# Moving the first block's group normalisation for the later halves from the vector engine to the scalar engine, with the semaphores around it reworked

A Trainium2 kernel in raw Bass, reviewed for correctness before it was run.

## The reference

~~~python
import numpy as np
import jax
import jax.numpy as jnp
def _softmax(x, axis=-1):
    return jax.nn.softmax(x, axis=axis)
def _gelu(x):
    return jax.nn.gelu(x, approximate=True)
def _silu(x):
    return jax.nn.silu(x)
def _sigmoid(x):
    return jax.nn.sigmoid(x)
def _layernorm(x, axis=-1, eps=1e-05):
    m = jnp.mean(x, axis=axis, keepdims=True)
    v = jnp.var(x, axis=axis, keepdims=True)
    return (x - m) / jnp.sqrt(v + eps)
def _scatter_add(tgt, idx, src, axis=0):
    return tgt.at[idx].add(src)
def _segment_sum(src, seg, n):
    return jax.ops.segment_sum(src, seg, n)
kernel_name = 'mk_conv_preact_d2_conv_nchw32_r2_99e93e'
def setup_inputs(seed: int=0):
    np.random.seed(seed)
    _w = jnp.asarray
    def _rec_inputs():
        import jax
        import jax.numpy as jnp
        _gk = jax.random.key(seed)
        x = -0.000125 + 0.9999 * jax.random.normal(jax.random.fold_in(_gk, 1), (16, 32, 128, 128), jnp.float32)
        return x
    x = _rec_inputs()
    def _L0_conv_setup():
        import jax, jax.numpy as jnp
        import numpy as np
        STRIDE = 1
        PADDING = 1
        key = jax.random.key(seed)
        k1, k2 = jax.random.split(key)
        x = jax.random.normal(k1, (16, 32, 128, 128), dtype=jnp.float32)
        weight = jax.random.normal(k2, (32, 32, 3, 3), dtype=jnp.float32) * 0.05
        threshold = jnp.array([0.04], dtype=jnp.float32)
        return {'x': x, 'weight': weight, 'threshold': threshold}
    _L0_conv_all = _L0_conv_setup()
    _L0_conv_in = {k: v for k, v in _L0_conv_all.items() if k in ('weight', 'threshold')}
    del _L0_conv_all
    def _L1_conv_setup():
        import jax, jax.numpy as jnp
        import numpy as np
        BS, CIN, COUT, H, W, K = (16, 32, 32, 112, 112, 5)
        key = jax.random.key(seed)
        k1, k2 = jax.random.split(key)
        img = jax.random.normal(k1, (BS, CIN, H, W), dtype=jnp.float32)
        kernel = jax.random.uniform(k2, (COUT, CIN, K, K), dtype=jnp.float32, minval=-0.1, maxval=0.1)
        bias = jnp.zeros((COUT,), dtype=jnp.float32)
        return {'img': img, 'kernel': kernel, 'bias': bias}
    _L1_conv_all = _L1_conv_setup()
    _L1_conv_in = {k: v for k, v in _L1_conv_all.items() if k in ('kernel', 'bias')}
    del _L1_conv_all
    return {'x': x, 'L0_conv_weight': _L0_conv_in['weight'], 'L0_conv_threshold': _L0_conv_in['threshold'], 'L1_conv_kernel': _L1_conv_in['kernel'], 'L1_conv_bias': _L1_conv_in['bias']}
def reference(x, L0_conv_weight, L0_conv_threshold, L1_conv_kernel, L1_conv_bias):
    import jax
    import jax.numpy as jnp
    def _L0_conv_ref(x, weight, threshold):
        import jax, jax.numpy as jnp
        import numpy as np
        STRIDE = 1
        PADDING = 1
        out_c = weight.shape[0]
        thr = jnp.maximum(threshold, 0.0)
        score = jnp.sum(jnp.abs(weight), axis=0) / float(out_c)
        mask = (score - thr > 0.0).astype(weight.dtype)
        ratio = jnp.sum(mask) / mask.size
        mask0 = (score > 0.0).astype(weight.dtype)
        mask = jnp.where(ratio <= 0.01, mask0, mask)
        w_masked = weight * mask[None, :, :, :]
        out = jax.lax.conv_general_dilated(x, w_masked, window_strides=(STRIDE, STRIDE), padding=((PADDING, PADDING), (PADDING, PADDING)), dimension_numbers=('NCHW', 'OIHW', 'NCHW'))
        return out
    def _L1_conv_ref(img, kernel, bias):
        import jax, jax.numpy as jnp
        import numpy as np
        BS, CIN, COUT, H, W, K = (16, 32, 32, 112, 112, 5)
        out_c, in_c, k, _ = kernel.shape
        bs, _, h, w = img.shape
        new_h, new_w = (h + k - 1, w + k - 1)
        pad = (k - 1) // 2
        pimg = jnp.pad(img, ((0, 0), (0, 0), (pad, pad), (pad, pad)))
        kc = k // 2
        idx = np.arange(k)
        kny = (k - 1 - idx - kc) % new_h
        knx = (k - 1 - idx - kc) % new_w
        pkernel = jnp.zeros((out_c, in_c, new_h, new_w), img.dtype)
        pkernel = pkernel.at[:, :, kny[:, None], knx[None, :]].set(kernel)
        X = jnp.fft.fft2(pimg)
        Kf = jnp.fft.fft2(pkernel)
        Y = jnp.einsum('bihw,oihw->bohw', X, Kf)
        y = jnp.fft.ifft2(Y).real
        return y[:, :, pad:new_h - pad, pad:new_w - pad] + bias[None, :, None, None]
    def _gn(v, G=16, eps=1e-05):
        B_, C_, H_, W_ = v.shape
        g = v.reshape(B_, G, C_ // G, H_, W_)
        m = jnp.mean(g, axis=(2, 3, 4), keepdims=True)
        s = jnp.var(g, axis=(2, 3, 4), keepdims=True)
        return ((g - m) / jnp.sqrt(s + eps)).reshape(v.shape)
    def _ln_c(v, eps=1e-06):
        m = jnp.mean(v, axis=1, keepdims=True)
        s = jnp.var(v, axis=1, keepdims=True)
        return (v - m) / jnp.sqrt(s + eps)
    def _ln_t(v, eps=1e-05):
        m = jnp.mean(v, axis=-1, keepdims=True)
        s = jnp.var(v, axis=-1, keepdims=True)
        return (v - m) / jnp.sqrt(s + eps)
    def _to_tokens(v):
        B_, C_, H_, W_ = v.shape
        return v.reshape(B_, C_, H_ * W_).transpose(0, 2, 1)
    def _from_tokens(t, like):
        B_, C_, H_, W_ = like.shape
        return t.transpose(0, 2, 1).reshape(B_, C_, H_, W_)
    x = x + _L0_conv_ref(_gn(x), L0_conv_weight, L0_conv_threshold)
    x = x + _L1_conv_ref(_gn(x), L1_conv_kernel, L1_conv_bias)
    return x
_drawn_inputs = setup_inputs
def setup_inputs(seed=0):
    import zlib
    import numpy as np
    out = dict(_drawn_inputs(seed))
    spreads = {'L1_conv_bias': (0.0, 0.1)}
    factors = {}
    for name, (base, spread) in spreads.items():
        noise = np.random.default_rng([zlib.crc32(name.encode()), seed]).standard_normal(out[name].shape)
        drawn = base * np.exp(spread * noise) if base else spread * noise
        out[name] = jnp.asarray(drawn.astype(out[name].dtype))
    for name, factor in factors.items():
        out[name] = (out[name] * factor).astype(out[name].dtype)
    return out
~~~

## The kernel before

This version passed the check below.

~~~python
from contextlib import ExitStack
import concourse.bass as bass
import concourse.mybir as mybir
F32 = mybir.dt.float32
F16 = mybir.dt.float16
U32 = mybir.dt.uint32
ALU = mybir.AluOpType
ACT = mybir.ActivationFunctionType
AX = mybir.AxisListType
C = 32
Q = 4
P = Q * C
K3, K5 = 3, 5
GROUP = 2
EPS = 1e-5
BANKS = 4
LAG = 3
ALONE = 8
T3, T5 = K3 * K3, K5 * K5
X3_BANK, X5_BANK = 0, 4
X_SLOTS, MID_SLOTS = 2, 5
XB_SLOTS, MB_SLOTS = 6, 3
PIECES = 2
PIX = 2.0 ** 7
WTOP = 2.0 ** 14
def two_blocks(nc, x, w3_dram, thr_dram, w5_dram, bias_dram, mix_dram, out):
    N, _, H, W = x.shape
    HALVES = 2 * N
    STEPS = HALVES + LAG
    PITCH = W + 4
    A = H // (2 * Q * Q)
    R3, R5 = A * Q + K3 - 1, A * Q + K5 - 1
    with ExitStack() as ctx:
        def sbuf(name, shape, dt=F32):
            return ctx.enter_context(nc.sbuf_tensor(name, shape, dt))
        def sem(name):
            return ctx.enter_context(nc.semaphore(name))
        mv_dram = nc.dram_tensor("mv_scratch", (N, P, 2, 2), F32, kind="Internal").ap()
        x_bands = sbuf("x_bands", [P, XB_SLOTS, R3, W])
        mid_bands = sbuf("mid_bands", [P, MB_SLOTS, R5, W])
        x_own = sbuf("x_own", [P, X_SLOTS, BANKS, A * W])
        mid = sbuf("mid", [P, MID_SLOTS, BANKS, A * W])
        conv_out = sbuf("conv_out", [P, BANKS, A * W])
        x3_hi = sbuf("x3_hi", [P, R3, PITCH], F16)
        x3_lo = sbuf("x3_lo", [P, R3, PITCH], F16)
        x5_hi = sbuf("x5_hi", [P, R5, PITCH], F16)
        x5_lo = sbuf("x5_lo", [P, R5, PITCH], F16)
        mix = sbuf("mix", [P, P])
        bn_in = sbuf("bn_in", [P, 2, 2, BANKS, 6])
        bn_out = sbuf("bn_out", [P, 2, BANKS, 6])
        mv = sbuf("mv", [P, 2, 2])
        every_mv = sbuf("every_mv", [P, P, 2, 2])
        deviation = sbuf("deviation", [P, P])
        product = sbuf("product", [P, 2, P])
        sums = sbuf("sums", [P, 2, 2])
        gmean = sbuf("gmean", [P, 2])
        spread = sbuf("spread", [P, 1])
        gvar = sbuf("gvar", [P, 2])
        root = sbuf("root", [P, 2])
        rinv = sbuf("rinv", [P, 2])
        newton = sbuf("newton", [P, 2])
        gscale = sbuf("gscale", [P, 2])
        nbias = sbuf("nbias", [P, 2])
        zeros = sbuf("zeros", [P, 2 * W])
        w3 = sbuf("w3", [P, T3, C])
        w5 = sbuf("w5", [P, T5, C])
        w3n = sbuf("w3n", [P, T3, C])
        s3_hi = sbuf("s3_hi", [P, T3, C], F16)
        s3_lo = sbuf("s3_lo", [P, T3, C], F16)
        s5_hi = sbuf("s5_hi", [P, T5, C], F16)
        s5_lo = sbuf("s5_lo", [P, T5, C], F16)
        thr = sbuf("thr", [P, 1])
        bias = sbuf("bias", [P, 1])
        ones = sbuf("ones", [P, P])
        across = sbuf("across", [P, C])
        turned = sbuf("turned", [P, C])
        total = sbuf("total", [P, 2])
        warm = sbuf("warm", [P, A * W], F16)
        score = sbuf("score", [P, T3])
        mask = sbuf("mask", [P, T3])
        mask0 = sbuf("mask0", [P, T3])
        small = sbuf("small", [P, 8])
        bound = sbuf("bound", [P, 2])
        power = sbuf("power", [P, 2])
        wfac = sbuf("wfac", [P, 2])
        unscale = sbuf("unscale", [P, 2])
        psum = ctx.enter_context(nc.psum_tensor("psum", [P, 8, A * W], F32))
        w3_loaded = sem("w3_loaded")
        w_loaded = sem("w_loaded")
        w5_bounded = sem("w5_bounded")
        wchain = sem("wchain")
        ones_set = sem("ones_set")
        warm_set = sem("warm_set")
        zeroed = sem("zeroed")
        w5_split = sem("w5_split")
        x_bands_in = [sem(f"x_bands_in{n}") for n in range(XB_SLOTS)]
        mid_bands_in = [sem(f"mid_bands_in{n}") for n in range(MB_SLOTS)]
        x_own_in = [sem(f"x_own_in{n}") for n in range(X_SLOTS)]
        out_stored = [sem(f"out_stored{n}") for n in range(MID_SLOTS)]
        x3_hi_go = sem("x3_hi_go")
        x3_lo_go = sem("x3_lo_go")
        bank3_go = sem("bank3_go")
        x5_hi_go = sem("x5_hi_go")
        x5_lo_go = sem("x5_lo_go")
        w3_go = sem("w3_go")
        mean_go = sem("mean_go")
        var_go = sem("var_go")
        c3_whole = sem("c3_whole")
        a5_whole = sem("a5_whole")
        b5_begun = sem("b5_begun")
        b5_whole = sem("b5_whole")
        mean_mixed = sem("mean_mixed")
        var_mixed = sem("var_mixed")
        mv_ready = sem("mv_ready")
        mv_out = sem("mv_out")
        mv_in = sem("mv_in")
        mix_loaded = sem("mix_loaded")
        mid1_moved = sem("mid1_moved")
        hi3_done = sem("hi3_done")
        hi5_done = sem("hi5_done")
        act_scaled = sem("act_scaled")
        scale_known = sem("scale_known")
        zeros_set = sem("zeros_set")
        conv5_out = sem("conv5_out")
        root_ready = sem("root_ready")
        norm1 = sem("norm1")
        norm2 = sem("norm2")
        scaled = sem("scaled")
        mid_made = sem("mid_made")
        bn_x = sem("bn_x")
        bn_mid = sem("bn_mid")
        var_ready = sem("var_ready")
        gstep = sem("gstep")
        out_added = sem("out_added")
        late_out = sem("late_out")
        late_added = sem("late_added")
        def has3(s):
            return 0 <= s < HALVES
        def has5(s):
            return LAG <= s < HALVES + LAG
        def exchanged(s):
            if s == 2:
                return [("x", 2)]
            if not (3 <= s < HALVES and s % 2):
                return []
            return [("mid", s // 2)] + ([("x", (s + 3) // 2)] if (s + 3) // 2 < N else [])
        def exchange_number(s):
            return 1 if s == 2 else s // 2 + 1
        LATE = HALVES - LAG
        HALF_BANKS = BANKS // 2
        def added_before(k, b):
            return BANKS * min(k, LATE) + HALF_BANKS * max(k - LATE, 0) + b
        def column(kind):
            return slice(0, 1) if kind == "x" else slice(1, 2)
        ROOTS = [("x", 0), ("x", 1), ("mid", 0)] + [stat for t in range(HALVES) for stat in exchanged(t)]
        MOVES = Q * Q + 2
        ON_SCALAR = range(1, LAG + 1)
        CLEARED = 4 + XB_SLOTS + 2 * MB_SLOTS
        def quad(q):
            return slice(q * C, (q + 1) * C)
        def own_rows(image, r, j):
            return image.rearrange("c (r i m j) w -> r j c (i m) w", r=2, i=BANKS, j=Q)[r, j]
        def as_rows(t, j, slot, banks=slice(0, BANKS)):
            return t[quad(j), slot, banks, :].rearrange("p i (m w) -> p (i m) w", w=W)
        def band(r, i, halo):
            first = A * Q * (BANKS * r + i) - halo
            return max(first, 0), min(first + A * Q + 2 * halo, H), max(-first, 0)
        def pad_rows(r, halo):
            return (0, slice(0, halo)) if r == 0 else (Q - 1, slice(A * Q + halo, A * Q + 2 * halo))
        def piece(h, i, j):
            first = A * i - (1 if j >= 2 and i else 0)
            last = A * (i + 1) + (1 if j < 2 and i + 1 < BANKS else 0)
            top = 2 + j + A * (first - A * i)
            return (mid_bands[quad(i), h % MB_SLOTS, top:top + A * (last - first - 1) + 1:A, :],
                    as_rows(mid, j, h % MID_SLOTS)[:, first:last, :])
        block = ctx.enter_context(nc.Block())
        @block.sync
        def _(sp):
            def load_own(h):
                for j in range(Q):
                    sp.dma_start(as_rows(x_own, j, h % X_SLOTS), own_rows(x[h // 2], h % 2, j),
                                 ).then_inc(x_own_in[h % X_SLOTS], 16)
            def store_out(k, banks):
                for j in range(Q):
                    sp.dma_start(own_rows(out[k // 2], k % 2, j)[:, A * banks.start:A * banks.stop, :],
                                 as_rows(mid, j, k % MID_SLOTS, banks)).then_inc(out_stored[k % MID_SLOTS], 16)
            def load_bands(h):
                for i in range(Q):
                    y0, y1, at = band(h % 2, i, 1)
                    sp.dma_start(x_bands[quad(i), h % XB_SLOTS, at:at + y1 - y0, :], x[h // 2][:, y0:y1, :],
                                 ).then_inc(x_bands_in[h % XB_SLOTS], 16)
            def move_mid(h):
                sp.wait_ge(mid_made, PIECES * (h + 1))
                for i in range(Q):
                    for j in range(Q):
                        to, rows = piece(h, i, j)
                        sp.dma_start(to, rows).then_inc(mid_bands_in[h % MB_SLOTS], 16)
            def move_edges(n, source, to):
                sp.wait_ge(mid_made, PIECES * (2 * n + source + 1))
                for e in range(2):
                    if source < to:
                        sp.dma_start(mid_bands[quad(0), (2 * n + 1) % MB_SLOTS, e, :],
                                     mid[quad(2 + e), 2 * n % MID_SLOTS, BANKS - 1, (A - 1) * W:A * W],
                                     ).then_inc(mid_bands_in[(2 * n + 1) % MB_SLOTS], 16)
                    else:
                        sp.dma_start(mid_bands[quad(Q - 1), 2 * n % MB_SLOTS, 2 + A * Q + e, :],
                                     mid[quad(e), (2 * n + 1) % MID_SLOTS, 0, 0:W],
                                     ).then_inc(mid_bands_in[2 * n % MB_SLOTS], 16)
            for q in range(Q):
                sp.dma_start(w3[quad(q), :, :], w3_dram.rearrange("i a b o -> i (a b) o")).then_inc(w3_loaded, 16)
            sp.dma_start(thr[:, :], thr_dram.rearrange("(a o) -> a o", a=1).to_broadcast([P, 1])).then_inc(w3_loaded, 16)
            load_bands(0)
            load_bands(1)
            sp.dma_start(mix[:, :], mix_dram).then_inc(mix_loaded, 16)
            load_bands(2)
            load_bands(3)
            load_own(0)
            for q in range(Q):
                sp.dma_start(w5[quad(q), :, :], w5_dram.rearrange("i a b o -> i (a b) o")).then_inc(w_loaded, 16)
                sp.dma_start(bias[quad(q), :], bias_dram.rearrange("(o a) -> o a", a=1)).then_inc(w_loaded, 16)
            load_own(1)
            load_bands(4)
            move_mid(0)
            load_own(2)
            load_bands(5)
            move_edges(0, 1, 0)
            load_own(3)
            move_edges(0, 0, 1)
            load_bands(6)
            load_bands(7)
            move_mid(2)
            load_own(4)
            load_bands(8)
            for s in range(LAG, STEPS + 1):
                if has5(s - 1):
                    k = s - 1 - LAG
                    if k < LATE:
                        sp.wait_ge(out_added, BANKS * (k + 1))
                        store_out(k, slice(0, BANKS))
                    else:
                        sp.wait_ge(late_added, k - LATE + 1)
                        store_out(k, slice(HALF_BANKS, BANKS))
                        sp.wait_ge(out_added, added_before(k, HALF_BANKS))
                        store_out(k, slice(0, HALF_BANKS))
                if has3(s + XB_SLOTS):
                    sp.wait_ge(norm1, s + 2)
                    load_bands(s + XB_SLOTS)
                if has3(s):
                    if s % 2:
                        move_edges(s // 2, 1, 0)
                        move_edges(s // 2, 0, 1)
                    move_mid(s)
                    if has3(s + X_SLOTS):
                        load_own(s + X_SLOTS)
            for n in range(MID_SLOTS):
                sp.wait_ge(out_stored[n], 16 * Q * sum(1 if k < LATE else 2 for k in range(n, HALVES, MID_SLOTS)))
        @block.gpsimd
        def _(pool):
            for t in (x3_hi, x3_lo, x5_hi, x5_lo):
                nc.gpsimd.memset(t[:, :, 0:2], 0.0)
                nc.gpsimd.memset(t[:, :, PITCH - 2:PITCH], 0.0).then_inc(zeroed, 1)
            cleared = 4
            for n in range(XB_SLOTS):
                pool.wait_ge(zeroed, cleared)
                q, at = pad_rows(n % 2, 1)
                nc.gpsimd.memset(x_bands[quad(q), n, at, :], 0.0).then_inc(zeroed, 1)
                cleared += 1
            for n in range(MB_SLOTS):
                for r in range(2):
                    pool.wait_ge(zeroed, cleared)
                    q, at = pad_rows(r, 2)
                    nc.gpsimd.memset(mid_bands[quad(q), n, at, :], 0.0).then_inc(zeroed, 1)
                    cleared += 1
            pool.wait_ge(zeroed, CLEARED)
            pool.wait_ge(w5_bounded, 1)
            nc.gpsimd.tensor_scalar(w5[:, :, :], w5[:, :, :], wfac[:, 1:2], None, ALU.mult).then_inc(w5_split, 1)
            pool.wait_ge(w5_split, 1)
            nc.gpsimd.tensor_copy(s5_hi[:, :, :], w5[:, :, :]).then_inc(w5_split, 1)
            pool.wait_ge(w5_split, 2)
            nc.gpsimd.tensor_tensor(s5_lo[:, :, :], w5[:, :, :], s5_hi[:, :, :], ALU.subtract).then_inc(w5_split, 1)
            pool.wait_ge(mid_made, PIECES * 2)
            for i in range(Q):
                for j in range(Q):
                    to, rows = piece(1, i, j)
                    pool.dma_start(to, rows).then_inc(mid1_moved, 16)
            def add_out(k, b):
                pool.wait_ge(conv5_out, added_before(k, b + 1))
                m = mid[:, k % MID_SLOTS, b, :]
                nc.gpsimd.tensor_tensor(m, m, conv_out[:, b, :], ALU.add).then_inc(out_added, 1)
            for k in range(HALVES):
                for b in range(BANKS if k < LATE else HALF_BANKS):
                    add_out(k, b)
        @block.scalar
        def _(act):
            def take_root(stat):
                act.wait_ge(var_ready, ROOTS.index(stat) + 1)
                at = column(stat[0])
                nc.scalar.activation(root[:, at], gvar[:, at], ACT.Sqrt).then_inc(root_ready, 1)
            def high3(h):
                act.wait_ge(norm1, h + 1)
                if h:
                    act.wait_ge(c3_whole, h)
                nc.scalar.activation(x3_hi[:, :, 2:2 + W], x_bands[:, h % XB_SLOTS, :, :], ACT.Copy).then_inc(hi3_done, 1)
                act.drain().then_inc(x3_hi_go, 1)
            def high5(k):
                act.wait_ge(norm2, k + 1)
                if k:
                    act.wait_ge(b5_begun, k)
                nc.scalar.activation(x5_hi[:, :, 2:2 + W], mid_bands[:, k % MB_SLOTS, :, :], ACT.Copy).then_inc(hi5_done, 1)
            def scale_by(which, v):
                nonlocal by_scalar
                by_scalar += 1
                at = slice(which, which + 1)
                nc.scalar.activation(v, v, ACT.Identity, bias=nbias[:, at], scale=gscale[:, at]).then_inc(act_scaled, 1)
                act.wait_ge(act_scaled, by_scalar)
            def normalize3(h):
                act.wait_ge(scale_known, 1 if h < 2 else 2)
                act.wait_ge(x_bands_in[h % XB_SLOTS], 16 * Q * (h // XB_SLOTS + 1))
                act.wait_ge(bn_x, BANKS * (h + 1))
                scale_by(0, x_bands[:, h % XB_SLOTS, :, :])
                q, at = pad_rows(h % 2, 1)
                nc.scalar.activation(x_bands[quad(q), h % XB_SLOTS, at, :],
                                     zeros[quad(q), 0:W].rearrange("p (a w) -> p a w", w=W), ACT.Copy).then_inc(norm1, 1)
            def normalize5(k):
                n = k % MB_SLOTS
                act.wait_ge(scale_known, 3 + k // 2)
                act.wait_ge(mid_bands_in[n], 16 * (MOVES * (k // MB_SLOTS + 1) - (Q * Q if n == 1 else 0)))
                if k == 1:
                    act.wait_ge(mid1_moved, 16 * Q * Q)
                scale_by(1, mid_bands[:, n, :, :])
                q, at = pad_rows(k % 2, 2)
                nc.scalar.activation(mid_bands[quad(q), n, at, :],
                                     zeros[quad(q), :].rearrange("p (a w) -> p a w", w=W), ACT.Copy).then_inc(norm2, 1)
            def take_conv5(k, b):
                act.wait_ge(b5_whole, k + 1)
                if k:
                    act.wait_ge(out_added, added_before(k - 1, b + 1))
                nc.scalar.activation(conv_out[:, b, :], psum[:, X5_BANK + b, :], ACT.Identity,
                                     bias=bias[:, 0:1], scale=unscale[:, 1:2]).then_inc(conv5_out, 1)
            def spread_stats(s):
                e = exchange_number(s)
                act.wait_ge(mv_ready, e)
                act.dma_start(mv_dram[e - 1], mv[:, :, :]).then_inc(mv_out, 16)
            def gather_stats(s):
                e = exchange_number(s)
                act.wait_ge(mv_out, 16 * e)
                act.dma_start(every_mv[:, :, :, :].rearrange("p q k v -> p (q k v)"),
                              mv_dram[e - 1:e].rearrange("a q k v -> a (q k v)").to_broadcast([P, 4 * P]),
                              ).then_inc(mv_in, 16)
            by_scalar = 0
            act.wait_ge(zeros_set, 1)
            take_root(("x", 0))
            high3(0)
            normalize3(1)
            for s in range(STEPS + 1):
                gathered = exchanged(s - 1)
                if has5(s - 1):
                    k = s - 1 - LAG
                    for b in range(BANKS if k < LATE else HALF_BANKS):
                        take_conv5(k, b)
                if s > HALVES:
                    act.wait_ge(late_out, s - HALVES)
                if has5(s):
                    act.drain().then_inc(x5_hi_go, 1)
                if s == LAG:
                    spread_stats(s - 1)
                if gathered:
                    gather_stats(s - 1)
                    take_root(gathered[0])
                if s == 0:
                    high3(1)
                    take_root(("x", 1))
                    normalize3(2)
                elif s == 1:
                    high3(2)
                    normalize3(3)
                elif s == 2:
                    high3(3)
                    take_root(("mid", 0))
                    normalize5(0)
                    high5(0)
                else:
                    if has5(s + 1):
                        normalize5(s + 1 - LAG)
                    if has3(s + 1):
                        high3(s + 1)
                    if has5(s + 1):
                        high5(s + 1 - LAG)
                if len(gathered) > 1:
                    take_root(gathered[1])
                if exchanged(s) and s >= LAG:
                    spread_stats(s)
        @block.vector
        def _(dve):
            nc.vector.memset(warm[:, :], 1.0).then_inc(warm_set, 1)
            nc.vector.memset(zeros[:, :], 0.0).then_inc(zeros_set, 1)
            nc.vector.memset(ones[:, :], 1.0).then_inc(ones_set, 1)
            dve.wait_ge(ones_set, 1)
            steps_w = [0]
            steps_g = [0]
            def own_step(ins):
                steps_w[0] += 1
                ins.then_inc(wchain, 1)
                dve.wait_ge(wchain, steps_w[0])
            def stat_step(ins):
                steps_g[0] += 1
                ins.then_inc(gstep, 1)
                dve.wait_ge(gstep, steps_g[0])
            def over_partitions(to, src):
                own_step(nc.vector.tensor_scalar(across[:, :], ones[:, 0:C], src, None, ALU.mult))
                own_step(nc.vector.transpose(turned[:, :], across[:, :]))
                own_step(nc.vector.tensor_reduce(to, turned[:, :], AX.X, ALU.add))
            def largest(w, n):
                own_step(nc.vector.tensor_reduce(bound[:, n:n + 1], w[:, :, :].rearrange("p t o -> p (t o)"), AX.X,
                                                 ALU.max, apply_absolute_value=True))
            def power_of_two(n):
                at = slice(n, n + 1)
                over_partitions(total[:, at], bound[:, at])
                own_step(nc.vector.tensor_scalar(power[:, at], total[:, at], 2.0 ** -100, None, ALU.max))
                own_step(nc.vector.tensor_scalar(power[:, at].bitcast(U32), power[:, at].bitcast(U32), 0x7F800000, None,
                                                 ALU.bitwise_and))
                own_step(nc.vector.reciprocal(wfac[:, at], power[:, at]))
                own_step(nc.vector.tensor_scalar(wfac[:, at], wfac[:, at], WTOP, None, ALU.mult))
                own_step(nc.vector.tensor_scalar(unscale[:, at], power[:, at], 1.0 / (WTOP * PIX), None, ALU.mult))
            def split_w3():
                own_step(nc.vector.tensor_scalar(w3n[:, :, :], w3n[:, :, :], wfac[:, 0:1], None, ALU.mult))
                own_step(nc.vector.tensor_copy(s3_hi[:, :, :], w3n[:, :, :]))
                nc.vector.tensor_tensor(s3_lo[:, :, :], w3n[:, :, :], s3_hi[:, :, :], ALU.subtract).then_inc(w3_go, 1)
            def setup3():
                dve.wait_ge(w3_loaded, 16 * (Q + 1))
                own_step(nc.vector.tensor_reduce(score[:, :], w3[:, :, :], AX.X, ALU.add,
                                                 apply_absolute_value=True))
                own_step(nc.vector.tensor_scalar(small[:, 0:1], thr[:, :], 0.0, None, ALU.max))
                own_step(nc.vector.tensor_scalar(mask[:, :], score[:, :], 1.0 / C, small[:, 0:1], ALU.mult, ALU.subtract))
                own_step(nc.vector.tensor_scalar(mask[:, :], mask[:, :], 0.0, None, ALU.is_gt))
                own_step(nc.vector.tensor_scalar(mask0[:, :], score[:, :], 1.0 / C, 0.0, ALU.mult, ALU.is_gt))
                own_step(nc.vector.tensor_reduce(small[:, 1:2], mask[:, :], AX.X, ALU.add))
                over_partitions(small[:, 3:4], small[:, 1:2])
                own_step(nc.vector.tensor_scalar(small[:, 2:3], small[:, 3:4], 1.0 / (C * T3), 0.01,
                                                 ALU.mult, ALU.is_le))
                own_step(nc.vector.scalar_tensor_tensor(mask[:, :], mask0[:, :], small[:, 2:3], mask[:, :], ALU.mult, ALU.max))
                for t in range(T3):
                    ins = nc.vector.tensor_scalar(w3n[:, t, :], w3[:, t, :], mask[:, t:t + 1], None, ALU.mult)
                own_step(ins)
                largest(w3n, 0)
                power_of_two(0)
                split_w3()
            def stats_in(h, banks):
                dve.wait_ge(x_bands_in[h % XB_SLOTS], 16 * Q * (h // XB_SLOTS + 1))
                for b in banks:
                    rows = x_bands[:, h % XB_SLOTS, 1 + A * b:1 + A * (b + 1), :]
                    nc.vector.bn_stats(bn_in[:, h // 2 % 2, h % 2, b, :], rows.rearrange("p a w -> p (a w)")).then_inc(bn_x, 1)
            def aggregate(kind, n, told=None):
                if kind == "x":
                    dve.wait_ge(bn_x, BANKS * 2 * (n + 1))
                    src = bn_in[:, n % 2, :, :, :]
                else:
                    dve.wait_ge(bn_mid, BANKS * 2 * (n + 1))
                    src = bn_out[:, :, :, :]
                ins = nc.vector.bn_aggr(mv[:, 0 if kind == "x" else 1, :], src.rearrange("p r b k -> p (r b k)"))
                if told is not None:
                    ins.then_inc(told, 1)
            def mean_of(stat):
                at, number = column(stat[0]), ROOTS.index(stat)
                dve.wait_ge(mean_mixed, number + 1)
                stat_step(nc.vector.tensor_copy(gmean[:, at], psum[:, X5_BANK, 0:1]))
                stat_step(nc.vector.tensor_tensor(spread[:, :], mv[:, at.start, 0:1], gmean[:, at], ALU.subtract))
                stat_step(nc.vector.tensor_tensor(spread[:, :], spread[:, :], spread[:, :], ALU.mult))
                nc.vector.tensor_tensor(spread[:, :], spread[:, :], mv[:, at.start, 1:2], ALU.add).then_inc(var_go, 1)
            def variance_of(stat):
                dve.wait_ge(var_mixed, ROOTS.index(stat) + 1)
                nc.vector.tensor_scalar(gvar[:, column(stat[0])], psum[:, X5_BANK, 1:2], EPS, None, ALU.add).then_inc(var_ready, 1)
            def group_stats(stat):
                at = column(stat[0])
                means, variances = every_mv[:, :, at.start, 0], every_mv[:, :, at.start, 1]
                nc.vector.scalar_tensor_tensor(product[:, 0, :], variances, 1.0, mix[:, :], ALU.mult, ALU.mult,
                                               accum_out=sums[:, 0, at])
                stat_step(nc.vector.scalar_tensor_tensor(product[:, 1, :], means, 1.0, mix[:, :], ALU.mult, ALU.mult,
                                                         accum_out=gmean[:, at]))
                stat_step(nc.vector.scalar_tensor_tensor(deviation[:, :], means, gmean[:, at], mix[:, :],
                                                         ALU.subtract, ALU.mult))
                stat_step(nc.vector.scalar_tensor_tensor(product[:, 0, :], deviation[:, :], float(Q * GROUP), deviation[:, :],
                                                         ALU.mult, ALU.mult, accum_out=sums[:, 1, at]))
                nc.vector.scalar_tensor_tensor(gvar[:, at], sums[:, 0, at], EPS, sums[:, 1, at],
                                               ALU.add, ALU.add).then_inc(var_ready, 1)
            def scale_of(stat):
                at = column(stat[0])
                dve.wait_ge(root_ready, ROOTS.index(stat) + 1)
                stat_step(nc.vector.reciprocal(rinv[:, at], root[:, at]))
                stat_step(nc.vector.tensor_tensor(newton[:, at], gvar[:, at], rinv[:, at], ALU.mult))
                stat_step(nc.vector.tensor_tensor(newton[:, at], newton[:, at], rinv[:, at], ALU.mult))
                stat_step(nc.vector.tensor_scalar(newton[:, at], newton[:, at], -0.5, 1.5, ALU.mult, ALU.add))
                stat_step(nc.vector.scalar_tensor_tensor(gscale[:, at], rinv[:, at], PIX, newton[:, at],
                                                         ALU.mult, ALU.mult))
                if stat[0] == "mid" or stat[1] < 2:
                    nc.vector.scalar_tensor_tensor(nbias[:, at], gmean[:, at], -1.0, gscale[:, at],
                                                   ALU.mult, ALU.mult).then_inc(scale_known, 1)
            def normalize3(h):
                dve.wait_ge(x_bands_in[h % XB_SLOTS], 16 * Q * (h // XB_SLOTS + 1))
                v = x_bands[:, h % XB_SLOTS, :, :]
                nc.vector.tensor_scalar(v, v, gmean[:, 0:1], gscale[:, 0:1], ALU.subtract, ALU.mult).then_inc(scaled, 1)
                dve.wait_ge(scaled, h + 1 - (len(ON_SCALAR) if h else 0))
                q, at = pad_rows(h % 2, 1)
                nc.vector.memset(x_bands[quad(q), h % XB_SLOTS, at, :], 0.0).then_inc(norm1, 1)
            def low3(h):
                dve.wait_ge(hi3_done, h + 1)
                if h:
                    dve.wait_ge(c3_whole, h)
                nc.vector.tensor_tensor(x3_lo[:, :, 2:2 + W], x_bands[:, h % XB_SLOTS, :, :], x3_hi[:, :, 2:2 + W],
                                        ALU.subtract).then_inc(x3_lo_go, 1)
            def low5(k):
                dve.wait_ge(hi5_done, k + 1)
                if k:
                    dve.wait_ge(b5_whole, k)
                nc.vector.tensor_tensor(x5_lo[:, :, 2:2 + W], mid_bands[:, k % MB_SLOTS, :, :], x5_hi[:, :, 2:2 + W],
                                        ALU.subtract).then_inc(x5_lo_go, 1)
            def take_conv3(h):
                if h >= MID_SLOTS:
                    dve.wait_ge(out_stored[h % MID_SLOTS], 16 * Q * (h // MID_SLOTS))
                dve.wait_ge(x_own_in[h % X_SLOTS], 16 * Q * (h // X_SLOTS + 1))
                dve.wait_ge(c3_whole, h + 1)
                each = BANKS // PIECES
                for p in range(PIECES):
                    at = slice(each * p, each * (p + 1))
                    nc.vector.scalar_tensor_tensor(mid[:, h % MID_SLOTS, at, :],
                                                   psum[:, X3_BANK + at.start:X3_BANK + at.stop, :], unscale[:, 0:1],
                                                   x_own[:, h % X_SLOTS, at, :], ALU.mult, ALU.add).then_inc(mid_made, 1)
                dve.drain().then_inc(bank3_go, 1)
            def stats_out(h):
                for b in range(BANKS):
                    dve.wait_ge(mid_made, PIECES * h + b * PIECES // BANKS + 1)
                    nc.vector.bn_stats(bn_out[:, h % 2, b, :], mid[:, h % MID_SLOTS, b, :]).then_inc(bn_mid, 1)
            def take_late(k):
                dve.wait_ge(b5_whole, k + 1)
                if k == LATE:
                    dve.wait_ge(out_added, BANKS * LATE)
                else:
                    dve.wait_ge(late_added, k - LATE)
                at = slice(HALF_BANKS, BANKS)
                nc.vector.tensor_scalar(conv_out[:, at, :], psum[:, X5_BANK + at.start:X5_BANK + at.stop, :],
                                        unscale[:, 1:2], bias[:, 0:1], ALU.mult, ALU.add).then_inc(late_out, 1)
            def add_late(k):
                dve.wait_ge(late_out, k - LATE + 1)
                m = mid[:, k % MID_SLOTS, HALF_BANKS:BANKS, :]
                nc.vector.tensor_tensor(m, m, conv_out[:, HALF_BANKS:BANKS, :], ALU.add).then_inc(late_added, 1)
            setup3()
            stats_in(0, range(BANKS))
            stats_in(1, range(BANKS))
            aggregate("x", 0, mean_go)
            mean_of(("x", 0))
            variance_of(("x", 0))
            scale_of(("x", 0))
            dve.wait_ge(zeroed, CLEARED)
            normalize3(0)
            dve.drain().then_inc(bank3_go, 1)
            stats_in(2, range(BANKS))
            low3(0)
            stats_in(3, range(BANKS))
            aggregate("x", 1, mean_go)
            take_conv3(0)
            mean_of(("x", 1))
            low3(1)
            variance_of(("x", 1))
            scale_of(("x", 1))
            take_conv3(1)
            stats_out(0)
            low3(2)
            stats_out(1)
            aggregate("mid", 0, mean_go)
            dve.wait_ge(w_loaded, 16 * 2 * Q)
            largest(w5, 1)
            power_of_two(1)
            nc.vector.drain().then_inc(w5_bounded, 1)
            mean_of(("mid", 0))
            take_conv3(2)
            variance_of(("mid", 0))
            scale_of(("mid", 0))
            low3(LAG)
            stats_in(4, range(BANKS))
            stats_in(5, range(BANKS))
            aggregate("x", 2, mv_ready)
            low5(0)
            stats_out(2)
            dve.wait_ge(mix_loaded, 16)
            dve.wait_ge(mv_in, 16)
            group_stats(("x", 2))
            scale_of(("x", 2))
            normalize3(LAG + 1)
            stats_in(6, range(BANKS))
            take_conv3(LAG)
            stats_out(LAG)
            stats_in(7, range(BANKS))
            aggregate("mid", LAG // 2)
            aggregate("x", (LAG + 3) // 2, mv_ready)
            stats_in(8, range(BANKS))
            for s in range(LAG + 1, STEPS):
                gathered = exchanged(s - 1)
                if s > HALVES:
                    take_late(s - 1 - LAG)
                low5(s - LAG)
                if s > HALVES:
                    add_late(s - 1 - LAG)
                if has3(s):
                    low3(s)
                if gathered:
                    dve.wait_ge(mv_in, 16 * exchange_number(s - 1))
                    group_stats(gathered[0])
                    scale_of(gathered[0])
                if has3(s + 1):
                    normalize3(s + 1)
                if len(gathered) > 1:
                    group_stats(gathered[1])
                if has3(s + 5):
                    stats_in(s + 5, range(BANKS))
                if len(gathered) > 1:
                    scale_of(gathered[1])
                if has3(s):
                    take_conv3(s)
                    stats_out(s)
                if exchanged(s):
                    aggregate("mid", s // 2, None if len(exchanged(s)) > 1 else mv_ready)
                    if len(exchanged(s)) > 1:
                        aggregate("x", (s + 3) // 2, mv_ready)
            take_late(HALVES - 1)
            add_late(HALVES - 1)
        @block.tensor
        def _(pe):
            def pairs(w, src, k, bank, start=False, every=None):
                for dx in range(k):
                    x0 = 2 - k // 2 + dx
                    for dy in range(1, k):
                        at = dx * k + k - 1 - dy
                        for i in range(Q):
                            for J in range(2):
                                top = 2 * J + dy
                                ins = nc.tensor.matmul(
                                    psum[2 * C * J:2 * C * (J + 1), bank + i, :].rearrange("p (a w) -> p a w", a=A),
                                    w[quad(i), at:at + 2, :].rearrange("p t o -> p (t o)"),
                                    src[quad(i), top:top + A * (A - 1) + 1:A, x0:x0 + W],
                                    start=start and dx == 0 and dy == 1, stop=True, skip_group_check=True,
                                    tile_position=(i * C, 2 * C * J))
                    if dx == 1 and every is not None:
                        pe.nop().then_inc(every, -1)
                return ins
            def singles(w, src, k, bank, start=False):
                for dx in range(k):
                    x0 = 2 - k // 2 + dx
                    for i in range(Q):
                        for j in range(Q):
                            dy = 0 if j % 2 == 0 else k - 1
                            at = dx * k + k - 1 - dy
                            ins = nc.tensor.matmul(
                                psum[quad(j), bank + i, :].rearrange("p (a w) -> p a w", a=A), w[quad(i), at, :],
                                src[quad(i), j + dy:j + dy + A * (A - 1) + 1:A, x0:x0 + W],
                                start=start and dx == 0, stop=True, skip_group_check=True, tile_position=(i * C, j * C))
                return ins
            def high_image3():
                pe.wait_ge(bank3_go, 1)
                pe.wait_ge(x3_hi_go, 1)
                pairs(s3_hi, x3_hi, K3, X3_BANK, start=True, every=x3_hi_go)
                pairs(s3_lo, x3_hi, K3, X3_BANK, every=bank3_go)
                singles(s3_hi, x3_hi, K3, X3_BANK)
                singles(s3_lo, x3_hi, K3, X3_BANK)
            def low_image3():
                pe.wait_ge(x3_lo_go, 1)
                pairs(s3_hi, x3_lo, K3, X3_BANK, every=x3_lo_go)
                singles(s3_hi, x3_lo, K3, X3_BANK).then_inc(c3_whole, 1)
            def high_image5():
                pe.wait_ge(x5_hi_go, 1)
                singles(s5_hi, x5_hi, K5, X5_BANK, start=True)
                singles(s5_lo, x5_hi, K5, X5_BANK)
                pairs(s5_hi, x5_hi, K5, X5_BANK, every=x5_hi_go)
                pairs(s5_lo, x5_hi, K5, X5_BANK).then_inc(a5_whole, 1)
            def low_image5(step):
                pe.wait_ge(x5_lo_go, 1)
                singles(s5_hi, x5_lo, K5, X5_BANK).then_inc(b5_begun, 1)
                pe.reg_add(step, step, 1)
                pairs(s5_hi, x5_lo, K5, X5_BANK, every=x5_lo_go).then_inc(b5_whole, 1)
            def mix_mean(stat):
                pe.wait_ge(mean_go, ROOTS.index(stat) + 1)
                nc.tensor.matmul(psum[:, X5_BANK, 0:1], mix[:, :], mv[:, column(stat[0]).start, 0:1], start=True, stop=True,
                                 ).then_inc(mean_mixed, 1)
            def mix_variance(stat):
                pe.wait_ge(var_go, ROOTS.index(stat) + 1)
                nc.tensor.matmul(psum[:, X5_BANK, 1:2], mix[:, :], spread[:, 0:1], start=True, stop=True,
                                 ).then_inc(var_mixed, 1)
            def keep_warm(n):
                for _ in range(n):
                    nc.tensor.matmul(psum[:, X5_BANK + 3, :], warm[:, 0:P], warm[:, :], start=True, stop=True)
            pe.wait_ge(warm_set, 1)
            pe.wait_ge(mix_loaded, 16)
            mix_mean(("x", 0))
            mix_variance(("x", 0))
            keep_warm(16)
            pe.wait_ge(w3_go, 1)
            only = [pe.engine]
            step = pe.alloc_register("step")
            pe.reg_mov(step, 0)
            pe.br("lead_high")
            with nc.body("lead_high", valid_engines=only):
                high_image3()
                pe.br_eq(step, 1, on_true="lead_variance", on_false="lead_low")
            with nc.body("lead_variance", valid_engines=only):
                mix_variance(("x", 1))
                pe.br("lead_low")
            with nc.body("lead_low", valid_engines=only):
                low_image3()
                pe.reg_add(step, step, 1)
                pe.br_eq(step, 1, on_true="lead_mean", on_false="lead_later")
            with nc.body("lead_mean", valid_engines=only):
                mix_mean(("x", 1))
                keep_warm(4)
                pe.br("lead_high")
            with nc.body("lead_later", valid_engines=only):
                pe.br_lt(step, LAG, on_true="lead_warm", on_false="lead_mid")
            with nc.body("lead_warm", valid_engines=only):
                keep_warm(8)
                pe.br("lead_high")
            with nc.body("lead_mid", valid_engines=only):
                mix_mean(("mid", 0))
                mix_variance(("mid", 0))
                keep_warm(6)
            nc.switch_bb("lead_end")
            pe.wait_ge(w5_split, 3)
            pe.addr_align(256, offset=0, max_nops=0)
            pe.br("whole_step")
            with nc.body("whole_step", valid_engines=only):
                hint = pe.mark_branch_hint_location()
                high_image3()
                high_image5()
                low_image3()
                low_image5(step)
                pe.br_lt(step, HALVES, on_true="whole_step", on_false="before_last").branch_hint(hint)
            with nc.body("before_last", valid_engines=only):
                pe.br("last_steps")
            with nc.body("last_steps", valid_engines=only):
                high_image5()
                low_image5(step)
                pe.br_lt(step, STEPS, on_true="last_steps", on_false="all_done")
            nc.switch_bb("all_done")
_INS = ["x", "L0_conv_weight", "L0_conv_threshold", "L1_conv_kernel", "L1_conv_bias"]
def kernel(**inputs):
    import numpy as np
    import concourse.bacc as bacc
    from concourse.bass_utils import run_bass_kernel_spmd as run
    nc = bacc.Bacc("TRN2", target_bir_lowering=False, num_devices=1)
    arrays, args = {}, []
    for name in _INS:
        a = np.ascontiguousarray(inputs[name])
        if a.ndim == 4 and a.shape[2] in (K3, K5):
            a = np.ascontiguousarray(a.transpose(1, 3, 2, 0)[:, :, ::-1, :])
        arrays[name + "_dram"] = a
        args.append(nc.dram_tensor(name + "_dram", a.shape, mybir.dt.from_np(a.dtype), kind="ExternalInput").ap())
    group = (np.arange(P) % C) // GROUP
    mix = (group[:, None] == group[None, :]).astype(np.float32) / (Q * GROUP)
    arrays["mix_dram"] = mix
    args.append(nc.dram_tensor("mix_dram", mix.shape, F32, kind="ExternalInput").ap())
    shape = arrays["x_dram"].shape
    args.append(nc.dram_tensor("out_dram", shape, F32, kind="ExternalOutput").ap())
    two_blocks(nc, *args)
    return run(nc, [arrays], core_ids=[0]).results[0]["out_dram"]
~~~

## The change

The vector engine carries much of each steady-state step, so the in-place normalisation of `x_bands` for halves 4 and up moves to the scalar engine, which already handles halves 1 to 3. `scale_of` now publishes `nbias` and counts `scale_known` for every statistic, and the scalar engine waits on positions in `ROOTS`. Band slots are released to the sync engine by a new `low3_done` count, while a drain now raises `x3_lo_go`. The vector engine waits on `norm1` before it replaces a scale that the scalar engine may still be using.

~~~diff
--- before.py
+++ after.py
@@ -119,8 +119,9 @@
         hi3_done = sem("hi3_done")
         hi5_done = sem("hi5_done")
         act_scaled = sem("act_scaled")
         scale_known = sem("scale_known")
+        low3_done = sem("low3_done")
         zeros_set = sem("zeros_set")
         conv5_out = sem("conv5_out")
         root_ready = sem("root_ready")
         norm1 = sem("norm1")
@@ -153,9 +154,8 @@
         def column(kind):
             return slice(0, 1) if kind == "x" else slice(1, 2)
         ROOTS = [("x", 0), ("x", 1), ("mid", 0)] + [stat for t in range(HALVES) for stat in exchanged(t)]
         MOVES = Q * Q + 2
-        ON_SCALAR = range(1, LAG + 1)
         CLEARED = 4 + XB_SLOTS + 2 * MB_SLOTS
         def quad(q):
             return slice(q * C, (q + 1) * C)
         def own_rows(image, r, j):
@@ -242,9 +242,9 @@
                         store_out(k, slice(HALF_BANKS, BANKS))
                         sp.wait_ge(out_added, added_before(k, HALF_BANKS))
                         store_out(k, slice(0, HALF_BANKS))
                 if has3(s + XB_SLOTS):
-                    sp.wait_ge(norm1, s + 2)
+                    sp.wait_ge(low3_done, s + 1)
                     load_bands(s + XB_SLOTS)
                 if has3(s):
                     if s % 2:
                         move_edges(s // 2, 1, 0)
@@ -313,18 +313,18 @@
                 at = slice(which, which + 1)
                 nc.scalar.activation(v, v, ACT.Identity, bias=nbias[:, at], scale=gscale[:, at]).then_inc(act_scaled, 1)
                 act.wait_ge(act_scaled, by_scalar)
             def normalize3(h):
-                act.wait_ge(scale_known, 1 if h < 2 else 2)
+                act.wait_ge(scale_known, ROOTS.index(("x", h // 2)) + 1)
                 act.wait_ge(x_bands_in[h % XB_SLOTS], 16 * Q * (h // XB_SLOTS + 1))
                 act.wait_ge(bn_x, BANKS * (h + 1))
                 scale_by(0, x_bands[:, h % XB_SLOTS, :, :])
                 q, at = pad_rows(h % 2, 1)
                 nc.scalar.activation(x_bands[quad(q), h % XB_SLOTS, at, :],
                                      zeros[quad(q), 0:W].rearrange("p (a w) -> p a w", w=W), ACT.Copy).then_inc(norm1, 1)
             def normalize5(k):
                 n = k % MB_SLOTS
-                act.wait_ge(scale_known, 3 + k // 2)
+                act.wait_ge(scale_known, ROOTS.index(("mid", k // 2)) + 1)
                 act.wait_ge(mid_bands_in[n], 16 * (MOVES * (k // MB_SLOTS + 1) - (Q * Q if n == 1 else 0)))
                 if k == 1:
                     act.wait_ge(mid1_moved, 16 * Q * Q)
                 scale_by(1, mid_bands[:, n, :, :])
@@ -365,8 +365,13 @@
                 if s == LAG:
                     spread_stats(s - 1)
                 if gathered:
                     gather_stats(s - 1)
+                if s == LAG:
+                    take_root(gathered[0])
+                if s >= LAG and has3(s + 1):
+                    normalize3(s + 1)
+                if gathered and s > LAG:
                     take_root(gathered[0])
                 if s == 0:
                     high3(1)
                     take_root(("x", 1))
@@ -491,24 +496,25 @@
                 stat_step(nc.vector.tensor_tensor(newton[:, at], newton[:, at], rinv[:, at], ALU.mult))
                 stat_step(nc.vector.tensor_scalar(newton[:, at], newton[:, at], -0.5, 1.5, ALU.mult, ALU.add))
                 stat_step(nc.vector.scalar_tensor_tensor(gscale[:, at], rinv[:, at], PIX, newton[:, at],
                                                          ALU.mult, ALU.mult))
-                if stat[0] == "mid" or stat[1] < 2:
-                    nc.vector.scalar_tensor_tensor(nbias[:, at], gmean[:, at], -1.0, gscale[:, at],
-                                                   ALU.mult, ALU.mult).then_inc(scale_known, 1)
-            def normalize3(h):
+                nc.vector.scalar_tensor_tensor(nbias[:, at], gmean[:, at], -1.0, gscale[:, at],
+                                               ALU.mult, ALU.mult).then_inc(scale_known, 1)
+            def first_normalize3():
+                h = 0
                 dve.wait_ge(x_bands_in[h % XB_SLOTS], 16 * Q * (h // XB_SLOTS + 1))
                 v = x_bands[:, h % XB_SLOTS, :, :]
                 nc.vector.tensor_scalar(v, v, gmean[:, 0:1], gscale[:, 0:1], ALU.subtract, ALU.mult).then_inc(scaled, 1)
-                dve.wait_ge(scaled, h + 1 - (len(ON_SCALAR) if h else 0))
+                dve.wait_ge(scaled, 1)
                 q, at = pad_rows(h % 2, 1)
                 nc.vector.memset(x_bands[quad(q), h % XB_SLOTS, at, :], 0.0).then_inc(norm1, 1)
             def low3(h):
                 dve.wait_ge(hi3_done, h + 1)
                 if h:
                     dve.wait_ge(c3_whole, h)
                 nc.vector.tensor_tensor(x3_lo[:, :, 2:2 + W], x_bands[:, h % XB_SLOTS, :, :], x3_hi[:, :, 2:2 + W],
-                                        ALU.subtract).then_inc(x3_lo_go, 1)
+                                        ALU.subtract).then_inc(low3_done, 1)
+                dve.drain().then_inc(x3_lo_go, 1)
             def low5(k):
                 dve.wait_ge(hi5_done, k + 1)
                 if k:
                     dve.wait_ge(b5_whole, k)
@@ -550,9 +556,9 @@
             mean_of(("x", 0))
             variance_of(("x", 0))
             scale_of(("x", 0))
             dve.wait_ge(zeroed, CLEARED)
-            normalize3(0)
+            first_normalize3()
             dve.drain().then_inc(bank3_go, 1)
             stats_in(2, range(BANKS))
             low3(0)
             stats_in(3, range(BANKS))
@@ -584,9 +590,8 @@
             dve.wait_ge(mix_loaded, 16)
             dve.wait_ge(mv_in, 16)
             group_stats(("x", 2))
             scale_of(("x", 2))
-            normalize3(LAG + 1)
             stats_in(6, range(BANKS))
             take_conv3(LAG)
             stats_out(LAG)
             stats_in(7, range(BANKS))
@@ -605,15 +610,14 @@
                 if gathered:
                     dve.wait_ge(mv_in, 16 * exchange_number(s - 1))
                     group_stats(gathered[0])
                     scale_of(gathered[0])
-                if has3(s + 1):
-                    normalize3(s + 1)
                 if len(gathered) > 1:
                     group_stats(gathered[1])
                 if has3(s + 5):
                     stats_in(s + 5, range(BANKS))
                 if len(gathered) > 1:
+                    dve.wait_ge(norm1, s + 2)
                     scale_of(gathered[1])
                 if has3(s):
                     take_conv3(s)
                     stats_out(s)
~~~

## The check

The check is the build for the chip, then a run in the instruction-level simulator with its race detector on. The run must end, and the outputs must be finite and agree with the reference within bounds. The ways it can end:

A. it passes
B. a data race: two accesses to the same memory (SBUF, PSUM or DRAM) that nothing orders, a PSUM bank conflict among them
C. a semaphore race: a wait that different increments can meet, or an increment or clear that is not ordered with a wait and can change what the wait sees
D. deadlock or hang: instructions wait on each other for ever, whether the build finds the cycle, the simulator stops, or the run times out
E. NaN or inf turns up in an output or on the way
F. wrong values: finite, but they differ from the reference by more than the check allows
G. a read of memory that was never written or still holds another tile's data, or an access out of bounds
H. the build refuses the kernel: no space, an operand or instruction that the hardware rules do not allow, or a check of the builder such as low-precision accumulation
I. the chip stops the program with an error

## The review, before the run

Constants: `HALVES` = 32, `LAG` = 3, `STEPS` = 35, six `x_bands` slots. `ROOTS` runs x0, x1, mid0, x2, mid1, x3, ..., mid13, x15, mid14, mid15, which is 32 entries.

**Scale and bias column 0, the least trusted place.** The vector engine writes `gscale` and `nbias` in `scale_of`. The scalar engine reads them in `normalize3` for two halves.
- x3 replaces x2 at vector step 4. Halves 4 and 5 use x2, and `dve.wait_ge(norm1, s + 2)` asks for 6, which means halves 0 to 5 are normalised.
- `norm1` is raised by the pad write, which follows `act.wait_ge(act_scaled, by_scalar)`. The instruction that reads the scale has therefore finished.
- The last such wait is at s = 28, value 30, covering half 29. Halves 30 and 31 use x15.
- x2 replaces x1 without that wait. `scale_of(("x", 2))` needs `root_ready` 4, and that root follows `normalize3(3)` in scalar order. x1 over x0 is ordered the same way.
- `group_stats(gathered[1])` runs before the wait and overwrites `gmean` column 0. The scalar engine never reads `gmean`.
- Column 1: `take_root` of the next mid still follows `normalize5` of the previous image's second half.

**`scale_known` counts.** `scale_of` runs as x0, x1, mid0, x2, then (mid1, x3) at s = 4, up to (mid13, x15) at 28, mid14 at 30 and mid15 at 32. This is exactly `ROOTS` order, so each index plus one is the right value. Half 4 waits for 4, half 6 for 6, and `normalize5(2)` for 5.

**Deadlock.**
- At s = 3 the root of x2 comes before `normalize3(4)`, which needs the scale made from it. The `if s == LAG` placement is required and correct.
- At even s ≥ 4, `normalize3(s + 1)` uses a scale finished two vector steps earlier, so placing it before `take_root(gathered[0])` closes no cycle.
- The vector wait on `norm1` comes after `group_stats(gathered[1])`, so the scalar engine's second root can proceed.
- At odd s, `normalize3(s + 1)` needs a scale from vector step s - 1. That scale waits only on scalar step s - 1.
- `bn_x` for half s + 1 is complete by vector step s - 4 or in the prelude.

**`x_bands` slots.** `sp.wait_ge(low3_done, s + 1)` means `low3(s)` has read slot s % 6 before half s + 6 is loaded. `low3` itself waits on `hi3_done`, so the scalar read and the normalisation are covered. `low3` runs once per half, and the largest wait is 26. The prelude loads of halves 6, 7 and 8 follow `mid_made` waits that imply `low3(0)`, `low3(1)` and `low3(2)`. The scalar in-place write waits on `bn_x` and `x_bands_in`.

**`norm1`.** The vector engine gives the first increment. The scalar engine passes `high3(0)`, which waits for it, before adding its own. No threshold can be met by the wrong increments.

**`x3_lo_go`.** `dve.drain().then_inc(x3_lo_go, 1)` follows the write of `x3_lo`, the pattern already used for `x3_hi_go`. The next increment follows `c3_whole`, hence the tensor engine's decrement. One increment meets one decrement per half.

**Ordering formerly given by the vector `norm1`.** `high3(s + 1)` overwrites `x3_hi`, which `low3(s)` reads. It still waits on `c3_whole` s + 1, which follows `x3_lo_go` from that `low3`. `high5` waits on `b5_begun` and `move_mid` on `mid_made`, so neither relied on it.

**Other checks.**
- PSUM: no access or guard changes.
- Pads: the vector engine waits on `zeroed`, and this reaches the scalar engine through `norm1` ≥ 1. `zeros` is guarded by `zeros_set`.
- Names: `ON_SCALAR` and the old vector `normalize3` have no remaining uses. `first_normalize3` waits for `scaled` = 1.
- Numerics: x·g − m·g in fp32 replaces (x − m)·g, as halves 1 to 3 already do. The means are tiny, so cancellation is not a concern.
- Build: one more semaphore, still below the 256 on the core, of which some are reserved. Operand shapes match the earlier scalar calls.

Chances: A 92%, B 3%, C 1%, D 2%, E 0.3%, F 1%, G 0.3%, H 0.3%, I 0.1%.

Forecast: A

## The result

The version passed the check. It also gave the right result on a Trainium2 chip.

## An earlier try

An earlier version of this change failed with a data race:

~~~text
RaceCondition: Single-core race (core 0)
WRITE(x_bands) without proper synchronization with prior op READ(x_bands) which is DVE instruction #163, but this WRITE is only synchronized with DVE instructions through #157. The current op is SDMA packets on HWDGE queue of SP (qSPDynamicHW) engines 0,1,2,3,4,5,6,7,8,9,10,11,12,13,14,15 (#138 on engine 0).
Prior Instruction I-2850 : DVE TensorTensor wait:S[c3_whole]>=4 out=[dt.float16@x3_lo_set+2:[[2376, 128], [132, 18], [1, 128]]] in=[dt.float32@x_bands_set+9216:[[13824, 128], [1, 2304]], dt.float16@x3_hi_set+2:[[2376, 128], [132, 18], [1, 128]]] op=AluOpType.subtract  update:S[x3_lo_go]++1
Current Instruction I-200 :  SP DMACopy wait:S[norm1]>=6 out=[dt.float32@x_bands_set+9344:[[13824, 32], [1, 2176]]] in=[dt.float32@x_dram_set+2621440:[[16384, 32], [1, 2176]]] queue=qSPDynamicHW mode=Copy oob_is_err=True cce_op=AluOpType.bypass single_packet=False ant_dge_precooked=True  update:S[x_bands_in4]+=16
~~~

From that version to this one:

~~~diff
--- before.py
+++ after.py
@@ -120,6 +120,7 @@
         hi5_done = sem("hi5_done")
         act_scaled = sem("act_scaled")
         scale_known = sem("scale_known")
+        low3_done = sem("low3_done")
         zeros_set = sem("zeros_set")
         conv5_out = sem("conv5_out")
         root_ready = sem("root_ready")
@@ -242,7 +243,7 @@
                         sp.wait_ge(out_added, added_before(k, HALF_BANKS))
                         store_out(k, slice(0, HALF_BANKS))
                 if has3(s + XB_SLOTS):
-                    sp.wait_ge(norm1, s + 2)
+                    sp.wait_ge(low3_done, s + 1)
                     load_bands(s + XB_SLOTS)
                 if has3(s):
                     if s % 2:
@@ -511,7 +512,8 @@
                 if h:
                     dve.wait_ge(c3_whole, h)
                 nc.vector.tensor_tensor(x3_lo[:, :, 2:2 + W], x_bands[:, h % XB_SLOTS, :, :], x3_hi[:, :, 2:2 + W],
-                                        ALU.subtract).then_inc(x3_lo_go, 1)
+                                        ALU.subtract).then_inc(low3_done, 1)
+                dve.drain().then_inc(x3_lo_go, 1)
             def low5(k):
                 dve.wait_ge(hi5_done, k + 1)
                 if k:
~~~

## Which parts matter

Each of these was run through the same check:

- the change without its part at lines 246 to 317 (from `sp.wait_ge(norm1, s + 2)`) of the kernel before: failed with a data race ("RaceCondition: Single-core race (core 0) / WRITE(gscale) without proper synchronization with prior op READ(gscale) which is Activation instruction #20, but this WRITE is only synchronized with Activation instructions through #19. / Prior Instruction I-1509 : ACT Activation wait:S[bn_x]>=20 out=[dt.float32@x_bands_set+9216:[[13824, 128], [1, 2304]]] in=[dt.float32@x_bands_set+9216:[[13824, 128], [1, 2304]], dt.float32@nbias_set:[[2, 128], [1, 1]], dt.float32@gscale_set:[[2, 128], [1, 1]], 0] func=ActivationFunctionType.Identity  update:S[act_scaled]++1")

## Why

**Slot release, decided by the earlier try.** The vector engine reads `x_bands` slot h % 6 in `low3(h)`, and the sync engine refills that slot through `load_bands(s + XB_SLOTS)`. In the kernel before, `sp.wait_ge(norm1, s + 2)` was enough. The vector engine itself raised `norm1` for half s + 1, and its program had `low3(s)` ahead of that.

With normalisation moved, the scalar engine raises that count. It does not wait for `low3(s)` first.

The race message fits with numbers. The wait is `S[norm1]>=6`, so s is 4. The source offset 2621440 is 5 × 524288, so it is image 5, half 10, slot 4. The prior reader starts at 9216 = 4 × 2304, also slot 4, and waits for `c3_whole` 4, so it is `low3(4)`. The load was ordered behind vector instructions only through #157, while that read was #163.

`sp.wait_ge(low3_done, s + 1)` names the reader itself. Since `low3` waits on `hi3_done`, the scalar engine's read of the slot is covered as well.

`x3_lo_go` could not serve as that count: the tensor engine decrements it (`every=x3_lo_go`), so it is not a running total. The hand-over to the tensor engine moved to `dve.drain().then_inc(x3_lo_go, 1)`, placed after the write. The Trainium skill's page "PSUM — Partial Sum Buffer" says a drain waits for the engine to go idle, so an increment on it is a valid completion signal.

**Scale threshold, decided by the left-out part.** `normalize3(4)` is the first half now moved. It must wait for the x2 scale, the fourth entry of `ROOTS`. With the old `1 if h < 2 else 2`, its threshold had already been met by x1.

In that run the reader waits for `S[bn_x]>=20`, which is `BANKS * (h + 1)` with h = 4. The write of `gscale` was ordered only through Activation #19, and the read was #20. That fits `scale_of(("x", 2))`, which is ordered behind `take_root` but not behind the normalisation after it. The writing instruction is not printed, so that naming is a reading of the code.

The left-out part also held the slot wait. Its message therefore tests the threshold, and the earlier try tests the slot wait.

**Counts after publishing every scale.** `scale_of` runs in `ROOTS` order, so index plus one is the right threshold. `normalize5` had to change too. The old `3 + k // 2` would give 4 for half 2, which x2's scale now meets before mid1's exists (not run).

**Reuse of column 0.** When x3 replaces x2 at vector step 4, the readers are `normalize3(4)` and `normalize3(5)`. Two things order them: `dve.wait_ge(norm1, s + 2)`, and the `root_ready` wait inside `scale_of`. The scalar engine takes the second root after `normalize3(s + 1)` in its step. By this reading the `norm1` wait is a second guard; leaving it out was not run.

**No cycle at s = 3.** The scalar engine takes the root of x2, then waits in `normalize3(4)`. The vector engine's `scale_of(("x", 2))` waits for that root, then raises `scale_known`. With the normalisation first, each engine would wait for the other (not run).

**Numerics.** Halves 4 and up now use the scale-and-bias form that halves 1 to 3 already used. The values passed in the simulator and on the chip.

The evidence does not settle whether the `norm1` wait on the vector engine is needed, or whether any other placement of the drain would serve.

## On a chip

The simulator's pass does not show that the chip honours the hand-over of `x3_lo` by an increment on a drain; the PSUM page of the Trainium skill supports it, and the reported chip run gave the right result. How many chip runs or timings that covers is not shown.

## The review in hindsight

The forecast of A was right. The step that decided it was the slot check: "`sp.wait_ge(low3_done, s + 1)` means `low3(s)` has read slot s % 6 before half s + 6 is loaded". It followed the last reader rather than the normalisation count, and it covered the scalar read through `hi3_done`. The earlier try failed at exactly this place. The review also worked out the thresholds (half 4 waits for 4); the run with that part left out shows that the old value for half 4, which was 2, is too low.

One point was left out in the place it called least trusted. It credits `dve.wait_ge(norm1, s + 2)` with ordering x3's scale behind x2's readers, which holds, and it names the root as the order for x2 over x1 and for x1 over x0. In the scalar program, `take_root(gathered[1])` stands after `normalize3(s + 1)` in the same step, and `scale_of` begins by waiting on `root_ready`. The same argument therefore covers x3 and later, and the `norm1` wait appears to be redundant. This did not alter the verdict. One count was off: at s = 4, `normalize3(5)` uses the x2 scale, which is finished one vector step earlier, at step 3, not two. The conclusion that no cycle closes still holds.

## What to carry to other kernels

When work moves from one engine to another, list every wait on a semaphore that the moved work raised, and ask which other accesses on the old engine that wait also covered by program order. Check that the count which releases a buffer implies that every reader of it, on every engine, has finished, and that a count compared with a growing threshold is a running total that no other engine decrements. When a counter starts counting more events, recompute every threshold on it, since an old number can be met by an earlier event.
